# Residual graph layer with edge messages, MLP and weighted neighbour sums

A Trainium2 kernel in raw Bass, and a series of changes to it. Each change is traced through the code, then its result is given.

Each engine runs its own program, and semaphores alone order them. ACT, with statistics from DVE, normalises the nodes chunk by chunk, and SP stores the results in `h_dram` and, scaled, in `acc_dram[0]`. For every supertile of 512 edges, four to a group, SP loads `ea` and node rows into `hwin`, PE picks rows with one-hot products, DVE adds them, ACT applies the Relu, PE merges, and Pool scatters the sums into the four tables `acc_dram` with an accumulating DMA. Pool and DVE then add the four tables into `nodes`, and PE, ACT, DVE and Pool run the normalised MLP as a pipeline over chunks of seven nodes per partition. A last pass gathers MLP rows by source on Pool, weights them on ACT, sums them per destination window on PE and DVE, and adds them to `X`.

## The inputs

The reference program's inputs, by name, type and shape:

~~~text
x: float32 [12500, 128]
src: int32 [200000]
dst: int32 [200000]
edge_attr_128: float32 [200000, 128]
edge_weight: float32 [200000]
L0_gnn_eps: float32 [1]
L0_gnn_W1: float32 [128, 256]
L0_gnn_b1: float32 [256]
L0_gnn_gamma: float32 [256]
L0_gnn_beta: float32 [256]
L0_gnn_W2: float32 [256, 128]
L0_gnn_b2: float32 [128]
~~~

## The kernel

This version passes the check below. Parts that the changes do not touch are left out, as marked.

~~~python
from contextlib import ExitStack
import concourse.bass as bass
from concourse import mybir
P = 128
D = 128
H = 256
TILES = 4
SUPER = P * TILES
SUPERS = 4
GROUP = SUPER * SUPERS
WIN = 64
CHUNK = 7
TURN = -1
MOMENTS = 1
SECOND = CHUNK + 4
MOMENTS2 = SECOND + 1
H2 = MOMENTS2 + CHUNK
SUM_AHEAD = -3
LN_EPS = 1e-5
ALU = mybir.AluOpType
ACT = mybir.ActivationFunctionType
AX_X = mybir.AxisListType.X
F32 = mybir.dt.float32
BF16 = mybir.dt.bfloat16
I32 = mybir.dt.int32
def build(nc, x, src, dst, edge_attr, edge_weight, eps, W1, b1, gamma, beta, W2, b2, out):
    N = x.shape[0]
    E = src.shape[0]
    NJ = -(-N // P)
    NP = NJ * P
    full_parts, rest_nodes = N // NJ, N % NJ
    DUMP = NP
# ... lines 33 to 36 left out
    G = E // GROUP
# ... lines 38 to 41 left out
    ROWS = G + 1
    assert ROWS <= P
    widths = [P] * SUPERS
    def view_nodes(t):
        return t.rearrange("(p j) d -> p (j d)", j=NJ)
    def started(value):
        return not isinstance(value, int) or value > 0
    with ExitStack() as ctx:
        def dram(name, shape, dt):
            return nc.dram_tensor(name, shape, dt).ap()
        def sb(name, shape, dt=F32):
            return ctx.enter_context(nc.sbuf_tensor(name, shape, dt))
        def sem(name):
            return ctx.enter_context(nc.semaphore(name))
# ... lines 56 to 59 left out
        X = sb("X", [P, NJ * D])
# ... lines 61 to 102 left out
        def area(words, restart=False):
            if restart:
                place[0] = 0
            a = arena[:, place[0]:place[0] + words]
            place[0] += words
            assert place[0] <= arena_words
            return a
# ... lines 110 to 145 left out
        bank = [ctx.enter_context(nc.psum_tensor(f"bank{b}", [P, 512], F32)) for b in range(8)]
# ... lines 147 to 156 left out
        REL_MADE, WAY_OUT_MADE, FLAG_MADE, ROWS_MADE, PARTS_MADE = 2, 6, 8, 12, 19
        way_out_turned = sem("way_out_turned")
        flag_spread = sem("flag_spread")
        h_made = sem("h_made")
        eps1_ready = sem("eps1_ready")
        eh_ready = sem("eh_ready")
        sums_added = sem("sums_added")
        pool_turns = sem("pool_turns")
        dve_turns = sem("dve_turns")
        rel_cut = sem("rel_cut")
        flag_ready = sem("flag_ready")
        col_turned = sem("col_turned")
        col_ready = sem("col_ready")
        zeros_ready = sem("zeros_ready")
        cleared = sem("cleared")
        ln_stats = sem("ln_stats")
        ln_mv = sem("ln_mv")
        ln_std = sem("ln_std")
        ln_rstd = sem("ln_rstd")
        ln_nmr = sem("ln_nmr")
        h_stored = [sem(f"h_stored{b}") for b in range(2)]
        eh_stored = [sem(f"eh_stored{b}") for b in range(2)]
        ea_landed = [sem(f"ea_landed{c}") for c in range(SUPERS)]
        hwin_landed = [sem(f"hwin_landed{c}") for c in range(SUPERS)]
        dst_spread = sem("dst_spread")
        src_spread = sem("src_spread")
        onehotT_ready = sem("onehotT_ready")
        h_gathered = sem("h_gathered")
        h_added = sem("h_added")
        message_ready = sem("message_ready")
        same_ready = sem("same_ready")
        before_ready = sem("before_ready")
        dump_ready = sem("dump_ready")
        scatter_idx_ready = sem("scatter_idx_ready")
        merged = sem("merged")
        summed_ready = sem("summed_ready")
        scattered = [sem(f"scattered{t}") for t in range(TILES)]
        accs_landed = [sem(f"accs_landed{b}") for b in range(2)]
        pool_summed = sem("pool_summed")
        nodes_ready = sem("nodes_ready")
        nodes_turned = sem("nodes_turned")
        nodesT_ready = sem("nodesT_ready")
        h1_done = sem("h1_done")
        h1_ready = sem("h1_ready")
        mlp_stats = sem("mlp_stats")
        mlp_mv = sem("mlp_mv")
        mlp_std = sem("mlp_std")
        mlp_rstd = sem("mlp_rstd")
        mlp_nmr = sem("mlp_nmr")
        hn_ready = sem("hn_ready")
        hn_turned = sem("hn_turned")
# ... lines 208 to 226 left out
        agg_added = sem("agg_added")
        deg_stored = sem("deg_stored")
        deg_loaded = sem("deg_loaded")
        no_edge_ready = sem("no_edge_ready")
        h2_loaded = [sem(f"h2_loaded{b}") for b in range(4)]
        agg_copied = sem("agg_copied")
        agg_turned = sem("agg_turned")
        agg_out = sem("agg_out")
        own_ready = sem("own_ready")
        result_ready = sem("result_ready")
        stored = sem("stored")
        CONSTS = 11
        CLEARS = TILES + 2 + (TILES - 2) * chunks
        WEIGHTS = 7
        def part_cuts(n):
            cut = n // 16 * 16
            return [(a, b) for a, b in ((0, cut), (cut, n)) if b > a]
        node_cuts = [(a, b, NJ) for a, b in part_cuts(full_parts)]
        if rest_nodes:
            node_cuts.append((full_parts, full_parts + 1, rest_nodes))
        row_cuts = [(a, b, GROUP) for a, b in part_cuts(G)] + [(G, G + 1, rest)]
        def both_ways(eng, program):
            fast = eng.value_load(flag_i[0:1, 0:1], min_val=0, max_val=1)
            with eng.If(fast):
                program(1)
            with eng.Else():
                program(windows)
        def over_groups(eng, group):
            group(0, widths)
            with eng.Fori(1, G) as k:
                group(k, widths)
            group(G, tail)
        def over_chunks(eng, pair):
            pair(0)
            if chunks > 2:
                with eng.Fori(1, chunks // 2) as m:
                    pair(m)
        def over_turns(turn):
            first_pairs = -(-H2 // (2 * CHUNK))
            def run(eng):
                def chunk(m, b):
                    for t in range(CHUNK):
                        turn(m, b, t)
                for q in range(2 * first_pairs):
                    chunk(q // 2, q % 2)
                with eng.Fori(first_pairs, chunks // 2 - 1) as m:
                    chunk(m, 0)
                    chunk(m, 1)
                for q in range(chunks - 2, chunks + -(-H2 // CHUNK)):
                    chunk(q // 2, q % 2)
            return run
        def lagging(turn, lag):
            m, b, t = turn
            chunk, j = divmod(t - lag, CHUNK)
            pair, b = divmod(b + chunk, 2)
            if isinstance(m, int) and not 0 <= 2 * (m + pair) + b < chunks:
                return []
            return [(m + pair, b, j)]
        def number(m, b, j=0):
            return CHUNK * (2 * m + b) + j, (CHUNK * b + j) % 2
        def over_windows(eng, nw, step):
            if nw == 1:
                step(0)
            else:
                with eng.Fori(0, nw) as w:
                    step(w)
        def cols(i):
            return bass.ds(TILES * i, TILES)
        block = ctx.enter_context(nc.Block())
        @block.sync
        def _(sp):
# ... lines 298 to 302 left out
            with nc.allow_non_contiguous_dma(reason="one dst of each supertile, once"):
                nb = -(-E // SUPER)
                sp.dma_start(bases[0:1, 0:nb - 1], dst[0:(nb - 1) * SUPER].rearrange(
                    "(a s e) -> a s e", a=1, e=SUPER)[:, :, 0]).then_inc(idx_loaded, 16)
                sp.dma_start(bases[0:1, nb - 1:nb], dst[(nb - 1) * SUPER:(nb - 1) * SUPER + 1].rearrange(
                    "(a s) -> a s", a=1)).then_inc(idx_loaded, 16)
# ... lines 309 to 316 left out
            for row, of in ((b1_bc, b1), (b2_bc, b2), (eps_col, eps)):
                sp.dma_start(row[:, :], of.rearrange("(a n) -> a n", a=1).to_broadcast(row.shape)).then_inc(
                    weights_loaded, 16)
            sp.wait_ge(zeros_ready, 1)
            for t in range(TILES):
                sp.dma_start(acc_dram[t][DUMP:DUMP + P, :], zeros[:, 0:D]).then_inc(cleared, 16)
            sp.dma_start(h_dram[NP:NP + WIN, :], zeros[0:WIN, 0:D]).then_inc(cleared, 16)
            sp.dma_start(
                acc_dram[1][0:NP, :].rearrange("(p q n) d -> p q (n d)", p=P, q=chunks),
                zeros[:, :].rearrange("p (a n) -> p a n", a=1).to_broadcast([P, chunks, CHUNK * D]),
            ).then_inc(cleared, 16)
            def store_h(m):
                for b in range(2):
                    q = 2 * m + b
                    at = bass.ds(q * CHUNK * D, CHUNK * D)
                    for t in range(2, TILES):
                        sp.dma_start(view_nodes(acc_dram[t][0:NP, :])[:, at], zeros).then_inc(cleared, 16)
                    sp.wait_ge(h_made, q + 1)
                    sp.dma_start(view_nodes(h_dram[0:NP, :])[:, at], h_out[:, b, :]).then_inc(h_stored[b], 16)
                    sp.wait_ge(eh_ready, q + 1)
                    sp.dma_start(view_nodes(acc_dram[0][0:NP, :])[:, at], eh_out[:, b, :]).then_inc(
                        eh_stored[b], 16)
            over_chunks(sp, store_h)
            for b in range(2):
                sp.wait_ge(h_stored[b], 16 * (chunks // 2))
                sp.wait_ge(eh_stored[b], 16 * (chunks // 2))
            sp.wait_ge(cleared, 16 * CLEARS)
            sp.wait_ge(flag_ready, 1)
            sp.wait_ge(prep, PARTS_MADE)
            sp.wait_ge(col_ready, 3 * SUPERS)
            def loads(nw):
                def group(k, parts):
                    for c, n in enumerate(parts):
                        i = SUPERS * k + c
                        if started(k):
                            sp.wait_ge(merged, i - SUPERS + 1)
                        sp.dma_start(ea[0:n, c, :, :], edge_attr[bass.ds(SUPER * i, n * TILES), :].rearrange(
                            "(p t) d -> p t d", t=TILES)).then_inc(ea_landed[c], 16)
                        def window(w):
                            step = i * nw + w
                            last = i - SUPERS + 1 if nw == 1 else step
                            if started(last):
                                sp.wait_ge(h_gathered, last)
                            if nw == 1:
                                base = sp.value_load(bases[0:1, bass.ds(i, 1)], min_val=0, max_val=N - 1)
                            else:
                                base = w * WIN
                            sp.dma_start(hwin[0:WIN, c, :], h_dram[bass.ds(base, WIN), :]).then_inc(
                                hwin_landed[c], 16)
                        over_windows(sp, nw, window)
                over_groups(sp, group)
            both_ways(sp, loads)
            for t in range(TILES):
                sp.wait_ge(scattered[t], 16 * supers)
            def load_accs(m, b):
                q = 2 * m + b
                if started(q - 1):
                    sp.wait_ge(nodes_ready, q - 1)
                for t in range(TILES):
                    sp.dma_start(accs[:, b, t, :], view_nodes(acc_dram[t][0:NP, :])[
                        :, bass.ds(q * CHUNK * D, CHUNK * D)]).then_inc(accs_landed[b], 16)
            def store_h2(m, b):
                q = 2 * m + b
                sp.wait_ge(h2_ready, CHUNK * (q + 1))
                sp.dma_start(view_nodes(h2_dram)[:, bass.ds(q * CHUNK * D, CHUNK * D)], h2_out[:, b, :]).then_inc(
                    h2_stored[b], 16)
            for q in range(6):
# ... lines 384 to 390 left out
            sp.wait_ge(agg_added, 1)
            sp.dma_start(deg_dram.rearrange("(a n) -> a n", a=1), deg[:, 0:NP]).then_inc(deg_stored, 16)
            sp.wait_ge(deg_stored, 16)
            sp.dma_start(deg_nodes[:, :], deg_dram.rearrange("(p j) -> p j", j=NJ)).then_inc(deg_loaded, 16)
            def load_h2(b, q):
                if started(q - 3):
                    sp.wait_ge(result_ready, q - 3)
                sp.dma_start(h2_in[:, b, :, :], h2_dram.rearrange("(p j) d -> p j d", j=NJ)[
                    :, bass.ds(q * CHUNK, CHUNK), :]).then_inc(h2_loaded[b], 16)
            def store_result(m):
                sp.wait_ge(result_ready, 2 * (m + 1))
                at = bass.ds(m * 2 * CHUNK * D, 2 * CHUNK * D)
                for a, b in part_cuts(full_parts):
                    sp.dma_start(out[a * NJ:b * NJ, :].rearrange("(p j) d -> p (j d)", j=NJ)[:, at],
                                 X[a:b, at]).then_inc(stored, 16)
# ... lines 406 to 421 left out
        def _(pool):
            for rows in (dst_i, src_i, w_rows):
                nc.gpsimd.memset(rows, 0).then_inc(idx_zeroed, 1)
            nc.gpsimd.memset(zeros, 0.0).then_inc(zeros_ready, 1)
            nc.gpsimd.memset(ident[:, :], 0.0).then_inc(const_ready, 1)
            nc.gpsimd.memset(earlier[:, :], 1.0).then_inc(const_ready, 1)
            nc.gpsimd.memset(ones[:, :], 1.0).then_inc(const_ready, 1)
            nc.gpsimd.memset(ln_eps[:, :], LN_EPS).then_inc(const_ready, 1)
            nc.gpsimd.iota(lane[:, :], pattern=[[1, WIN]], base=0, channel_multiplier=0,
                           allow_small_or_imprecise_dtypes=True).then_inc(const_ready, 1)
# ... lines 432 to 435 left out
            nc.gpsimd.iota(dump_col[:, :], pattern=[[0, 1]], base=DUMP, channel_multiplier=1,
                           allow_small_or_imprecise_dtypes=True).then_inc(const_ready, 1)
            pool.wait_ge(const_ready, 8)
            nc.gpsimd.affine_select(out=ident[:, :], in_=ident[:, :], compare_op=ALU.not_equal, fill=1.0,
                                    base=0, pattern=[[-1, P]], channel_multiplier=1).then_inc(const_ready, 1)
            nc.gpsimd.affine_select(out=earlier[:, :], in_=earlier[:, :], compare_op=ALU.is_ge, fill=0.0,
                                    base=-1, pattern=[[-1, P]], channel_multiplier=1).then_inc(const_ready, 1)
            pool.wait_ge(const_ready, 10)
            nc.gpsimd.tensor_copy(ident_b[:, :], ident[:, :]).then_inc(const_ready, 1)
            pool.wait_ge(prep, REL_MADE)
            nc.gpsimd.affine_select(out=rel_f, in_=rel_f, compare_op=ALU.is_ge, fill=0.0, base=E - 1,
                                    pattern=[[-1, GROUP]], channel_multiplier=-GROUP).then_inc(rel_cut, 1)
            pool.wait_ge(weights_loaded, 16 * WEIGHTS)
            def add_b2(m):
                for b in range(2):
                    q = 2 * m + b
                    pool.wait_ge(h_made, q + 1)
                    at = bass.ds(q * CHUNK * D, CHUNK * D)
                    nc.gpsimd.tensor_tensor(
                        X[:, at].rearrange("p (j d) -> p j d", d=D), X[:, at].rearrange("p (j d) -> p j d", d=D),
                        b2_bc[:, :].rearrange("p (a d) -> p a d", a=1).to_broadcast([P, CHUNK, D]),
                        ALU.add).then_inc(b2_added, 1)
            over_chunks(pool, add_b2)
            pool.wait_ge(cleared, 16 * CLEARS)
            for b in range(2):
                pool.wait_ge(eh_stored[b], 16 * (chunks // 2))
            def scatter(k, parts):
                for c, n in enumerate(parts):
                    i = SUPERS * k + c
                    pool.wait_ge(scatter_idx_ready, i + 1)
                    pool.wait_ge(summed_ready, i + 1)
                    for t in range(TILES):
                        if started(i):
                            pool.wait_ge(scattered[t], 16 * i)
                        pool.sem_inc(pool_turns, 1)
                        nc.gpsimd.indirect_dma_start(
                            acc_dram[t], bass.IndirectOffsetOnAxis(scatter_idx[0:n, c, t:t + 1], 0),
                            summed[0:n, c % 2, t, :], None, compute_op=ALU.add).then_inc(scattered[t], 16)
            over_groups(pool, scatter)
            def sum_three(m, b):
                q = 2 * m + b
                pool.wait_ge(accs_landed[b], 16 * TILES * (m + 1))
                nc.gpsimd.tensor_tensor(accs[:, b, 2, :], accs[:, b, 2, :], accs[:, b, 3, :], ALU.add).then_inc(
                    pool_summed, 1)
                pool.wait_ge(pool_summed, 2 * q + 1)
                nc.gpsimd.tensor_tensor(accs[:, b, 1, :], accs[:, b, 1, :], accs[:, b, 2, :], ALU.add).then_inc(
                    pool_summed, 1)
            def norm(m, b):
                pool.wait_ge(mlp_nmr, 2 * m + b + 1)
                pool.sem_inc(pool_turns, 1)
                for j in range(CHUNK):
                    nc.gpsimd.tensor_scalar(h1[:, b, j, :], h1[:, b, j, :], rstd[:, b, j:j + 1],
                                            nmr[:, b, j:j + 1], ALU.mult, ALU.add).then_inc(hn_ready, 1)
            sum_three(0, 0)
            sum_three(0, 1)
            sum_three(1, 0)
            with pool.Fori(0, chunks // 2 - 2) as m:
                norm(m, 0)
                sum_three(m + 1, 1)
                norm(m, 1)
                sum_three(m + 2, 0)
            norm(chunks // 2 - 2, 0)
            sum_three(chunks // 2 - 1, 1)
            norm(chunks // 2 - 2, 1)
            for b in range(2):
                norm(chunks // 2 - 1, b)
            for b in range(2):
                pool.wait_ge(h2_stored[b], 16 * (chunks // 2))
            def gathers(nw):
                def group(k, parts):
                    for c, n in enumerate(parts):
                        i = SUPERS * k + c
                        pool.wait_ge(gather_idx_ready, i + 1)
                        if started(i - SUPERS + 1):
                            pool.wait_ge(agg_done, (i - SUPERS + 1) * nw)
                        pool.sem_inc(pool_turns, 1)
                        for t in range(TILES):
                            nc.gpsimd.indirect_dma_start(
                                gathered[0:n, c, t, :], None, h2_dram,
                                bass.IndirectOffsetOnAxis(gather_idx[0:n, c, t:t + 1], 0)).then_inc(gathered_landed[c], 16)
                over_groups(pool, group)
            both_ways(pool, gathers)
            pool.wait_ge(no_edge_ready, 1)
            def own(f, places):
                for b in range(places):
                    q = 4 * f + b
                    pool.wait_ge(h2_loaded[b], 16 * (f + 1))
                    nc.gpsimd.tensor_tensor(
                        h2_in[:, b, :, :], h2_in[:, b, :, :],
                        no_edge[:, bass.ds(q * CHUNK, CHUNK)].rearrange("p (j a) -> p j a", a=1).to_broadcast(
                            [P, CHUNK, D]), ALU.mult).then_inc(own_ready, 1)
# ... lines 527 to 532 left out
        def _(pe):
            pe.wait_ge(const_ready, CONSTS)
            pe.wait_ge(prep, WAY_OUT_MADE)
            nc.tensor.transpose(bank[0][0:1, 0:P], spread[:, 3:4], ident[:, :]).then_inc(way_out_turned, 1)
            pe.wait_ge(prep, FLAG_MADE)
            nc.tensor.matmul(bank[1][:, 0:1], ones[0:1, :], flag_f[:, :], start=True, stop=True).then_inc(
                flag_spread, 1)
            pe.wait_ge(prep, ROWS_MADE)
            n = 0
            for rows in (src_f, rel_f, w_rows):
                for c in range(SUPERS):
                    if n >= 2:
                        pe.wait_ge(col_ready, n - 1)
                    for t in range(TILES):
                        last = nc.tensor.transpose(bank[2 + n % 2][:, t * P:(t + 1) * P],
# ... lines 548 to 550 left out
            pe.wait_ge(flag_ready, 1)
            pe.wait_ge(prep, PARTS_MADE)
            pe.wait_ge(col_ready, 3 * SUPERS)
            def edges(nw):
                def spread_rows(k, c, i):
# ... lines 556 to 570 left out
                    def window(w):
                        step = i * nw + w
                        pe.wait_ge(onehotT_ready, step + 1)
                        pe.wait_ge(hwin_landed[c], 16 * (k * nw + w + 1))
                        last = i - 1 if nw == 1 else step
                        if started(last):
                            pe.wait_ge(h_added, last)
                        for t in range(TILES):
                            mm = nc.tensor.matmul(gath_ps[b][0:n, t * D:(t + 1) * D],
                                                  onehotT[0:WIN, b, t:n * TILES:TILES], hwin[0:WIN, c, :],
                                                  start=True, stop=True)
                        mm.then_inc(h_gathered, 1)
# ... lines 583 to 593 left out
                def group(k, parts, following):
                    for c, n in enumerate(parts):
                        i = SUPERS * k + c
                        ahead = (k, c + 1, parts[c + 1]) if c + 1 < len(parts) else following
                        if ahead:
                            spread_rows(ahead[0], ahead[1], i + 1)
                        merge(c, n, i)
                        if ahead:
                            gather(*ahead, i + 1)
# ... lines 603 to 612 left out
            def turn_nodes(m, b, j):
                n, s = number(m, b, j)
                if j == 0:
                    pe.wait_ge(nodes_ready, 2 * m + b + 1)
                if started(n - 1):
                    pe.wait_ge(nodesT_ready, n - 1)
                nc.tensor.transpose(nodesT_ps[s][:, 0:P], nodes[:, b, j * D:(j + 1) * D],
                                    ident[:, :]).then_inc(nodes_turned, 1)
            def first_product(m, b, j):
                n, s = number(m, b, j)
                pe.wait_ge(nodesT_ready, n + 1)
                if started(n - 1):
                    pe.wait_ge(h1_ready, n - 1)
                nc.tensor.matmul(h1_ps[s][:, 0:H], nodesT[:, s, :], W1_sb[:, :], start=True,
                                 stop=True).then_inc(h1_done, 1)
# ... lines 628 to 657 left out
                def group(k, parts):
                    for c, n in enumerate(parts):
                        i = SUPERS * k + c
                        b = c % 2
                        def window(w):
                            step = i * nw + w
                            pe.wait_ge(weighted, TILES * (i + 1))
                            pe.wait_ge(onehot_ready, step + 1)
                            last = step - 1 if nw == 1 else step
                            if started(last):
                                pe.wait_ge(sums_added, 2 * last)
                            for t in range(TILES):
                                nc.tensor.matmul(agg_ps[b][:, 0:WIN], gathered[0:n, c, t, :], onehot[0:n, b, t, :],
                                                 start=t == 0, stop=t == TILES - 1)
                            for t in range(TILES):
                                mm = nc.tensor.matmul(deg_ps[b][0:1, 0:WIN], ones[0:n, 0:1], onehot[0:n, b, t, :],
                                                      start=t == 0, stop=t == TILES - 1)
                            mm.then_inc(agg_done, 1)
                        over_windows(pe, nw, window)
# ... lines 677 to 691 left out
        def _(act):
            n = 0
            for col in (src_col, rel_col, w_col):
                for c in range(SUPERS):
                    act.wait_ge(col_turned, n + 1)
                    nc.scalar.copy(
                        col[:, :].rearrange("p (k c t) -> p c t k", c=SUPERS, t=TILES)[:, c, :, :],
                        bank[2 + n % 2][:, :].rearrange("p (t k) -> p t k", t=TILES)[:, :, 0:ROWS],
                    ).then_inc(col_ready, 1)
                    n += 1
            act.wait_ge(const_ready, CONSTS)
# ... lines 703 to 707 left out
                    nc.scalar.activation(std[:, b, :], mv[:, b, :, 1], ACT.Sqrt, bias=ln_eps[:, 0:1]).then_inc(
                        ln_std, 1)
                    act.wait_ge(ln_nmr, q + 1)
                    if started(m):
                        act.wait_ge(h_stored[b], 16 * m)
                        act.wait_ge(eh_ready, q - 1)
                    for j in range(CHUNK):
                        last = nc.scalar.activation(h_out[:, b, j * D:(j + 1) * D],
                                                    X[:, bass.ds((q * CHUNK + j) * D, D)], ACT.Relu,
                                                    scale=rstd[:, b, j:j + 1], bias=nmr[:, b, j:j + 1])
                    last.then_inc(h_made, 1)
            over_chunks(act, norm_x)
            act.wait_ge(flag_ready, 1)
            for b in range(2):
                act.wait_ge(h_stored[b], 16 * (chunks // 2))
            def messages(nw):
                def group(k, parts):
                    for c, n in enumerate(parts):
                        i = SUPERS * k + c
                        b = c % 2
                        act.wait_ge(h_added, (i + 1) * nw)
                        nc.scalar.activation(ea[0:n, c, :, :], ea[0:n, c, :, :], ACT.Relu).then_inc(message_ready, 1)
                        act.wait_ge(merged, i + 1)
                        if started(i - 1):
                            for t in range(TILES):
                                act.wait_ge(scattered[t], 16 * (i - 1))
                        nc.scalar.copy(summed[0:n, b, :, :], sum_ps[b][0:n, :].rearrange(
                            "p (t d) -> p t d", t=TILES)).then_inc(summed_ready, 1)
                over_groups(act, group)
            both_ways(act, messages)
            for t in range(TILES):
                act.wait_ge(scattered[t], 16 * supers)
            def turned_nodes(m, b, j):
                n, s = number(m, b, j)
                act.wait_ge(nodes_turned, n + 1)
                if started(n - 1):
                    act.wait_ge(h1_done, n - 1)
                nc.scalar.copy(nodesT[:, s, :], nodesT_ps[s][:, 0:P]).then_inc(nodesT_ready, 1)
# ... lines 746 to 754 left out
            def first_std(m, b):
                act.wait_ge(mlp_mv, number(m, b)[0] + CHUNK)
                nc.scalar.activation(std[:, b, :], mv[:, b, :, 1], ACT.Sqrt, bias=ln_eps[:, 0:1]).then_inc(
                    mlp_std, 1)
            def second_std(m, b):
                act.wait_ge(ln2_mv, number(m, b)[0] + CHUNK)
                nc.scalar.activation(std2[:, :], mv2[:, :, 1], ACT.Sqrt, bias=ln_eps[:, 0:1]).then_inc(ln2_std, 1)
            def make_h2(m, b, j):
# ... lines 763 to 783 left out
            half = aggT_words // 2
            nc.scalar.copy(aggT[:, half:], win_first[:, 0:1].to_broadcast([P, aggT_words - half])).then_inc(
                agg_zeroed, 1)
            turned_nodes(0, 0, 0)
# ... lines 788 to 790 left out
            def index(c, n, i):
                nc.scalar.copy(gather_idx[0:n, c, :], src_col[0:n, cols(i)]).then_inc(gather_idx_ready, 1)
            def weigh(k, parts, following):
                for c, n in enumerate(parts):
                    i = SUPERS * k + c
                    act.wait_ge(gathered_landed[c], 16 * TILES * (k + 1))
                    if c < len(following):
                        index(c, following[c], i + SUPERS)
                    for t in range(TILES):
                        nc.scalar.activation(gathered[0:n, c, t, :], gathered[0:n, c, t, :], ACT.Copy,
                                             scale=w_col[0:n, bass.ds(TILES * i + t, 1)]).then_inc(weighted, 1)
            for c in range(SUPERS):
                index(c, P, c)
# ... lines 804 to 810 left out
            def copies(m):
                for b in range(2):
                    q = 2 * m + b
                    if started(q - 1):
                        act.wait_ge(agg_turned, q - 1)
                    nc.scalar.copy(aggT_chunk[:, b, :, :], sums[:, bass.ds(q * CHUNK, CHUNK), :]).then_inc(
                        agg_copied, 1)
            over_chunks(act, copies)
        @block.vector
        def _(dve):
            done = [0]
            def prep_step(ins):
                ins.then_inc(prep, 1)
                done[0] += 1
                dve.wait_ge(prep, done[0])
            def by_super(rows):
                return rows.rearrange("p (c e) -> p c e", c=SUPERS)
# ... lines 828 to 866 left out
            def norm_x(m):
                for b in range(2):
                    q = 2 * m + b
                    for j in range(CHUNK):
                        nc.vector.bn_stats(stats[:, b, j, :], X[:, bass.ds((q * CHUNK + j) * D, D)]).then_inc(
                            ln_stats, 1)
                    dve.wait_ge(ln_stats, CHUNK * (q + 1))
# ... lines 874 to 885 left out
            def scale_h(b, q, m):
                dve.wait_ge(eps1_ready, 1)
                dve.wait_ge(h_made, q + 1)
                if started(m):
                    dve.wait_ge(eh_stored[b], 16 * m)
                nc.vector.tensor_scalar(eh_out[:, b, :], h_out[:, b, :], eps_col[:, 0:1], None,
                                        ALU.mult).then_inc(eh_ready, 1)
            over_chunks(dve, norm_x)
            scale_h(1, chunks - 1, chunks // 2 - 1)
            dve.wait_ge(flag_ready, 1)
            dve.wait_ge(col_ready, 3 * SUPERS)
            def messages(nw):
                def one_hot(c, n, i, step, w):
                    nc.vector.tensor_scalar(onehotT[0:WIN, c % 2, 0:n * TILES], dst_bc[c % 2][0:WIN, 0:n * TILES],
                                            win_node[0:WIN, bass.ds(w, 1)], None, ALU.is_equal).then_inc(
                                                onehotT_ready, 1)
                def merge_plan(c, n, i):
                    b = c % 2
                    dve.wait_ge(src_spread, i + 1)
                    if started(i - 1):
                        dve.wait_ge(merged, i - 1)
                    nc.vector.tensor_tensor(
                        same[0:n, b, :, 0:n],
# ... lines 909 to 925 left out
                def add_h(c, n, k, i, step):
                    dve.wait_ge(ea_landed[c], 16 * (k + 1))
                    dve.wait_ge(h_gathered, step + 1)
                    if nw > 1 and started(step):
                        dve.wait_ge(h_added, step)
                    nc.vector.tensor_tensor(ea[0:n, c, :, :], ea[0:n, c, :, :], gath_ps[c % 2][0:n, :].rearrange(
                        "p (t d) -> p t d", t=TILES), ALU.add).then_inc(h_added, 1)
                def group(k, parts):
                    for c, n in enumerate(parts):
                        i = SUPERS * k + c
                        dve.wait_ge(dst_spread, i + 1)
                        if nw == 1:
                            one_hot(c, n, i, i, 0)
                            merge_plan(c, n, i)
                            add_h(c, n, k, i, i)
                        else:
                            merge_plan(c, n, i)
                            with dve.Fori(0, nw) as w:
                                one_hot(c, n, i, i * nw + w, w)
                                add_h(c, n, k, i, i * nw + w)
                over_groups(dve, group)
            both_ways(dve, messages)
            for t in range(TILES):
                dve.wait_ge(scattered[t], 16 * supers)
            dve.wait_ge(b2_added, chunks)
            nc.vector.memset(aggT[:, 0:aggT_words // 2], 0.0).then_inc(agg_zeroed, 1)
            def sum_all(m, b):
                dve.wait_ge(pool_summed, 2 * (2 * m + b + 1))
                if started(2 * m + b - 1):
                    dve.wait_ge(nodes_turned, number(m, b)[0] - CHUNK)
                nc.vector.tensor_tensor(nodes[:, b, :], accs[:, b, 0, :], accs[:, b, 1, :], ALU.add).then_inc(
                    nodes_ready, 1)
            def first_product(m, b, j):
                n, s = number(m, b, j)
                dve.wait_ge(h1_done, n + 1)
                if started(n - 2 * CHUNK + 1):
                    dve.wait_ge(hn_turned, n - 2 * CHUNK + 1)
                nc.vector.tensor_tensor(h1[:, b, j, :], h1_ps[s][:, 0:H], b1_bc[:, :], ALU.add).then_inc(h1_ready, 1)
            def first_stats(m, b, j):
                dve.wait_ge(h1_ready, number(m, b, j)[0] + 1)
                nc.vector.bn_stats(stats[:, b, j, :], h1[:, b, j, :]).then_inc(mlp_stats, 1)
            def first_moments(m, b):
                dve.wait_ge(mlp_stats, number(m, b)[0] + CHUNK)
                dve.sem_inc(dve_turns, 1)
                for j in range(CHUNK):
                    nc.vector.bn_aggr(mv[:, b, j, :], stats[:, b, j, :]).then_inc(mlp_mv, 1)
            def first_norm(m, b):
                q = 2 * m + b
                dve.wait_ge(mlp_std, q + 1)
                nc.vector.reciprocal(rstd[:, b, :], std[:, b, :]).then_inc(mlp_rstd, 1)
                dve.wait_ge(mlp_rstd, q + 1)
                nc.vector.scalar_tensor_tensor(out=nmr[:, b, :], in0=mv[:, b, :, 0], scalar=-1.0,
                                               in1=rstd[:, b, :], op0=ALU.mult, op1=ALU.mult).then_inc(mlp_nmr, 1)
            def second_product(m, b, j):
                n, s = number(m, b, j)
                own = X[:, bass.ds(n * D, D)]
                dve.wait_ge(mlp_done, n + 1)
                nc.vector.tensor_tensor(own, own, mlp_ps[s][:, 0:D], ALU.add).then_inc(x1_ready, 1)
            def second_stats(m, b, j):
                n, _ = number(m, b, j)
                dve.wait_ge(x1_ready, n + 1)
                dve.sem_inc(dve_turns, 1)
                nc.vector.bn_stats(stats2[:, j, :], X[:, bass.ds(n * D, D)]).then_inc(ln2_stats, 1)
            def second_moments(m, b):
                dve.wait_ge(ln2_stats, number(m, b)[0] + CHUNK)
                dve.sem_inc(dve_turns, 1)
                for j in range(CHUNK):
                    nc.vector.bn_aggr(mv2[:, j, :], stats2[:, j, :]).then_inc(ln2_mv, 1)
            def second_norm(m, b):
                q = 2 * m + b
                dve.wait_ge(ln2_std, q + 1)
                if started(q - 1):
                    dve.wait_ge(h2_ready, number(m, b)[0] - CHUNK)
                nc.vector.reciprocal(rstd2[:, b, :], std2[:, :]).then_inc(ln2_rstd, 1)
                dve.wait_ge(ln2_rstd, q + 1)
                nc.vector.scalar_tensor_tensor(out=nmr2[:, b, :], in0=mv2[:, :, 0], scalar=-1.0,
                                               in1=rstd2[:, b, :], op0=ALU.mult, op1=ALU.mult).then_inc(ln2_nmr, 1)
            def turn(*at):
# ... lines 1004 to 1009 left out
                for node in lagging(at, 0):
                    first_product(*node)
                for node in lagging(at, SECOND):
                    second_product(*node)
                for chunk in first_whole:
                    first_norm(*chunk)
                for node in lagging(at, 0):
                    first_stats(*node)
                for node in lagging(at, SECOND):
                    second_stats(*node)
                for chunk in second_whole:
                    second_norm(*chunk)
                for m, b, j in lagging(at, SUM_AHEAD):
                    if j == 0:
                        sum_all(m, b)
            sum_all(0, 0)
            over_turns(turn)(dve)
            for b in range(2):
                dve.wait_ge(h2_stored[b], 16 * (chunks // 2))
            dve.wait_ge(agg_zeroed, 2)
            dve.wait_ge(deg_zeroed, 1)
            def one_hot(b, n, rel):
                nc.vector.tensor_tensor(
                    onehot[0:n, b, :, :],
                    lane[0:n, :].rearrange("p (a v) -> p a v", a=1).to_broadcast([n, TILES, WIN]),
                    rel.rearrange("p (t a) -> p t a", a=1).to_broadcast([n, TILES, WIN]),
                    ALU.is_equal).then_inc(onehot_ready, 1)
            def add_sums(b, step, base):
                at = bass.ds(base, WIN)
                dve.wait_ge(agg_done, step + 1)
                if started(step):
                    dve.wait_ge(sums_added, 2 * step)
                nc.vector.tensor_tensor(aggT[:, at], aggT[:, at], agg_ps[b][:, 0:WIN], ALU.add).then_inc(
                    sums_added, 1)
                nc.vector.tensor_tensor(deg[:, at], deg[:, at], deg_ps[b][0:1, 0:WIN], ALU.add).then_inc(
                    sums_added, 1)
            def sums(nw):
                def group(k, parts):
                    for c, n in enumerate(parts):
                        i = SUPERS * k + c
                        if nw == 1:
                            if started(i - 1):
                                dve.wait_ge(agg_done, i - 1)
                            one_hot(c % 2, n, rel_col[0:n, cols(i)])
                            if started(i):
                                add_sums((c - 1) % 2, i - 1, dve.value_load(
                                    bases[0:1, bass.ds(i - 1, 1)], min_val=0, max_val=N - 1))
                        else:
                            with dve.Fori(0, nw) as w:
                                nc.vector.tensor_scalar(rel_win[0:n, :], rel_col[0:n, cols(i)],
                                                        win_first[0:n, bass.ds(w, 1)], None,
                                                        ALU.subtract).then_inc(rel_shifted, 1)
                                dve.wait_ge(rel_shifted, i * nw + w + 1)
                                one_hot(c % 2, n, rel_win[0:n, :])
                                add_sums(c % 2, i * nw + w, w * WIN)
# ... lines 1065 to 1075 left out
            def results(f, places):
                for pair in range(0, places, 2):
                    for b in (pair, pair + 1):
                        q = 4 * f + b
                        dve.wait_ge(agg_turned, q + 1)
                        for j0, j1 in ((0, 4), (4, CHUNK)):
                            own = X[:, bass.ds((q * CHUNK + j0) * D, (j1 - j0) * D)]
                            nc.vector.tensor_tensor(own, own, bank[4 + 2 * (b % 2) + j0 // 4][:, 0:(j1 - j0) * D],
                                                    ALU.add).then_inc(agg_out, 1)
                    for b in (pair, pair + 1):
                        q = 4 * f + b
# ... lines 1087 to 1089 left out
                        nc.vector.tensor_tensor(own, own, h2_in[:, b, :, :].rearrange("p j d -> p (j d)"),
                                                ALU.add).then_inc(result_ready, 1)
            results(0, 4)
            with dve.Fori(1, chunks // 4) as f:
# ... lines 1094 to 1096 left out
_INS = ["x", "src", "dst", "edge_attr_128", "edge_weight", "L0_gnn_eps", "L0_gnn_W1", "L0_gnn_b1",
        "L0_gnn_gamma", "L0_gnn_beta", "L0_gnn_W2", "L0_gnn_b2"]
def kernel(**inputs):
# ... lines 1100 to 1105 left out
    for name in _INS:
        a = _np.ascontiguousarray(inputs[name])
        arrays[f"in_{name}"] = a
        args.append(nc.dram_tensor(f"in_{name}", a.shape, _mybir.dt.from_np(a.dtype), kind="ExternalInput").ap())
    shape = arrays["in_x"].shape
    args.append(nc.dram_tensor("out_0", shape, _mybir.dt.float32, kind="ExternalOutput").ap())
# ... lines 1112 to 1115 left out
~~~

## The check

Each version is built for the chip and then run in the instruction-level simulator with its race detector on. The run must end, and the outputs must be finite and agree with the reference within bounds. A version can fail by a data race (a PSUM bank conflict among them), a semaphore race, a deadlock, NaN or inf, wrong values, a read of memory that it has not written, or a refusal by the build. The simulator fills memory that was never written with NaN and refuses most reads of bytes that still belong to an earlier tile.

## Change 1, to the kernel above

~~~diff
--- before.py
+++ after.py
@@ -15,7 +15,6 @@
 SECOND = CHUNK + 4
 MOMENTS2 = SECOND + 1
 H2 = MOMENTS2 + CHUNK
-SUM_AHEAD = -3
 LN_EPS = 1e-5
 ALU = mybir.AluOpType
 ACT = mybir.ActivationFunctionType
@@ -192,7 +191,8 @@
         summed_ready = sem("summed_ready")
         scattered = [sem(f"scattered{t}") for t in range(TILES)]
         accs_landed = [sem(f"accs_landed{b}") for b in range(2)]
-        pool_summed = sem("pool_summed")
+        pair_summed = sem("pair_summed")
+        first_summed = sem("first_summed")
         nodes_ready = sem("nodes_ready")
         nodes_turned = sem("nodes_turned")
         nodesT_ready = sem("nodesT_ready")
@@ -472,30 +472,33 @@
                             acc_dram[t], bass.IndirectOffsetOnAxis(scatter_idx[0:n, c, t:t + 1], 0),
                             summed[0:n, c % 2, t, :], None, compute_op=ALU.add).then_inc(scattered[t], 16)
             over_groups(pool, scatter)
-            def sum_three(m, b):
+            def sum_all(m, b):
                 q = 2 * m + b
                 pool.wait_ge(accs_landed[b], 16 * TILES * (m + 1))
-                nc.gpsimd.tensor_tensor(accs[:, b, 2, :], accs[:, b, 2, :], accs[:, b, 3, :], ALU.add).then_inc(
-                    pool_summed, 1)
-                pool.wait_ge(pool_summed, 2 * q + 1)
-                nc.gpsimd.tensor_tensor(accs[:, b, 1, :], accs[:, b, 1, :], accs[:, b, 2, :], ALU.add).then_inc(
-                    pool_summed, 1)
+                for t in (0, 2):
+                    nc.gpsimd.tensor_tensor(accs[:, b, t, :], accs[:, b, t, :], accs[:, b, t + 1, :],
+                                            ALU.add).then_inc(pair_summed, 1)
+                pool.wait_ge(pair_summed, 2 * q)
+                if started(q - 1):
+                    pool.wait_ge(nodes_turned, number(m, b)[0] - CHUNK)
+                nc.gpsimd.tensor_tensor(nodes[:, b, :], accs[:, b, 0, :], accs[:, b, 2, :], ALU.add).then_inc(
+                    nodes_ready, 1)
             def norm(m, b):
                 pool.wait_ge(mlp_nmr, 2 * m + b + 1)
                 pool.sem_inc(pool_turns, 1)
                 for j in range(CHUNK):
                     nc.gpsimd.tensor_scalar(h1[:, b, j, :], h1[:, b, j, :], rstd[:, b, j:j + 1],
                                             nmr[:, b, j:j + 1], ALU.mult, ALU.add).then_inc(hn_ready, 1)
-            sum_three(0, 0)
-            sum_three(0, 1)
-            sum_three(1, 0)
+            pool.wait_ge(nodes_ready, 1)
+            sum_all(0, 1)
+            sum_all(1, 0)
             with pool.Fori(0, chunks // 2 - 2) as m:
                 norm(m, 0)
-                sum_three(m + 1, 1)
+                sum_all(m + 1, 1)
                 norm(m, 1)
-                sum_three(m + 2, 0)
+                sum_all(m + 2, 0)
             norm(chunks // 2 - 2, 0)
-            sum_three(chunks // 2 - 1, 1)
+            sum_all(chunks // 2 - 1, 1)
             norm(chunks // 2 - 2, 1)
             for b in range(2):
                 norm(chunks // 2 - 1, b)
@@ -949,11 +952,13 @@
                 dve.wait_ge(scattered[t], 16 * supers)
             dve.wait_ge(b2_added, chunks)
             nc.vector.memset(aggT[:, 0:aggT_words // 2], 0.0).then_inc(agg_zeroed, 1)
-            def sum_all(m, b):
-                dve.wait_ge(pool_summed, 2 * (2 * m + b + 1))
-                if started(2 * m + b - 1):
-                    dve.wait_ge(nodes_turned, number(m, b)[0] - CHUNK)
-                nc.vector.tensor_tensor(nodes[:, b, :], accs[:, b, 0, :], accs[:, b, 1, :], ALU.add).then_inc(
+            def sum_first():
+                dve.wait_ge(accs_landed[0], 16 * TILES)
+                for t in (0, 2):
+                    nc.vector.tensor_tensor(accs[:, 0, t, :], accs[:, 0, t, :], accs[:, 0, t + 1, :],
+                                            ALU.add).then_inc(first_summed, 1)
+                dve.wait_ge(first_summed, 2)
+                nc.vector.tensor_tensor(nodes[:, 0, :], accs[:, 0, 0, :], accs[:, 0, 2, :], ALU.add).then_inc(
                     nodes_ready, 1)
             def first_product(m, b, j):
                 n, s = number(m, b, j)
@@ -1019,10 +1024,7 @@
                     second_stats(*node)
                 for chunk in second_whole:
                     second_norm(*chunk)
-                for m, b, j in lagging(at, SUM_AHEAD):
-                    if j == 0:
-                        sum_all(m, b)
-            sum_all(0, 0)
+            sum_first()
             over_turns(turn)(dve)
             for b in range(2):
                 dve.wait_ge(h2_stored[b], 16 * (chunks // 2))
~~~

The change replaces `sum_three` and the vector engine's `sum_all` by a `sum_all` on Pool, with the first chunk summed by the vector engine in `sum_first`. Two things are to be checked: whether Pool's `nodes_turned` waits in `sum_all` can be met before the `norm` calls that follow them, and whether the `pair_summed` wait of `2 * q` covers both pair sums of chunk `q`.

For q of 2 and more, Pool's `sum_all` waits for `number(m, b)[0] - CHUNK` = 7(q - 1) transposes, all chunks through q - 2, the last user of that half of `nodes`. `sum_all(1, 0)` needs chunk 0 only, which `sum_first` supplies. DVE's `first_product` asks for `hn_turned` only from n = 14, so no `norm` is involved. In the loop `sum_all(m + 1, 1)` needs chunks through 2m + 1, all summed earlier. The last one's products reuse `h1` of chunk 2m - 1, already normed. `norm(m, 1)` waits for `mlp_nmr`, hence for the statistics of chunk 2m + 1, so it comes after those transposes. `sum_all(m + 2, 0)` stands to chunk 2m + 2 and `norm(m + 1, 0)` in the same relation. The waits can be met.

Chunk 0's pairs count on `first_summed`. Pool starts at q = 1 and adds two to `pair_summed` per chunk, so `2 * q` is reached only with both pairs of chunk q complete. `pool.wait_ge(nodes_ready, 1)` puts DVE's count first, so `nodes_ready` q + 1 means chunk q.

Verdict: it passes the check.

Result: the version passed the check.

## Change 2, on top of change 1

~~~diff
--- before.py
+++ after.py
@@ -15,6 +15,7 @@
 SECOND = CHUNK + 4
 MOMENTS2 = SECOND + 1
 H2 = MOMENTS2 + CHUNK
+SUM_AHEAD = -3
 LN_EPS = 1e-5
 ALU = mybir.AluOpType
 ACT = mybir.ActivationFunctionType
@@ -489,7 +490,6 @@
                 for j in range(CHUNK):
                     nc.gpsimd.tensor_scalar(h1[:, b, j, :], h1[:, b, j, :], rstd[:, b, j:j + 1],
                                             nmr[:, b, j:j + 1], ALU.mult, ALU.add).then_inc(hn_ready, 1)
-            pool.wait_ge(nodes_ready, 1)
             sum_all(0, 1)
             sum_all(1, 0)
             with pool.Fori(0, chunks // 2 - 2) as m:
~~~

The change removes Pool's wait on `nodes_ready` ahead of `sum_all(0, 1)` and defines the constant `SUM_AHEAD` again. Two things are to be checked: whether a `nodes_ready` count of 1 always means that `sum_first` has written `nodes[:, 0, :]` when `turn_nodes` reads it, and whether `load_accs` refills `accs[:, 0]` only after `sum_first` has read it.

Two engines raise `nodes_ready`: DVE once in `sum_first`, Pool once per `sum_all`. `sum_all(0, 1)` waits for `accs_landed[1]` at 64 and `pair_summed` at 2. At q = 1 `started(q - 1)` is false, so it has no `nodes_turned` wait either. With `pool.wait_ge(nodes_ready, 1)` gone, no line puts its increment behind that of `sum_first`, which itself stands behind DVE's `scattered` and `b2_added` waits. For chunk 0 `turn_nodes` waits for `nodes_ready` 1. Pool alone can supply that count while `nodes[:, 0, :]` is still unwritten, so a count of 1 does not always mean `sum_first`.

At q = 2 `load_accs` waits for `nodes_ready` 1 and then refills `accs[:, 0]`. Pool's increment can release SP while `sum_first` is still reading that half. Even when DVE counts first, Pool's step from 1 to 2 is not ordered after SP's wait, so either update can meet it: a semaphore race, and a real one between unsynchronised engines.

The version it starts from builds without `SUM_AHEAD`, so defining it alters nothing.

Verdict: it fails with a semaphore race.

Result: the version failed with a semaphore race.

~~~text
SemaphoreRace: Pool (I-1206) increments semaphore 158:nodes_ready from 1 to 2 and is not ordered after SP (I-661)'s wait for it >= 1, which can be met by DVE (I-6322) (incremented it to 1) and also by this update: on hardware the wait may pass after either.
~~~

## Change 3, to the kernel above

~~~diff
--- before.py
+++ after.py
@@ -329,8 +329,6 @@
                 for b in range(2):
                     q = 2 * m + b
                     at = bass.ds(q * CHUNK * D, CHUNK * D)
-                    for t in range(2, TILES):
-                        sp.dma_start(view_nodes(acc_dram[t][0:NP, :])[:, at], zeros).then_inc(cleared, 16)
                     sp.wait_ge(h_made, q + 1)
                     sp.dma_start(view_nodes(h_dram[0:NP, :])[:, at], h_out[:, b, :]).then_inc(h_stored[b], 16)
                     sp.wait_ge(eh_ready, q + 1)
~~~

The change removes from `store_h` the DMAs that write `zeros` to the node rows of `acc_dram[2]` and `acc_dram[3]`. Two things are to be checked: whether `cleared` still reaches the `16 * CLEARS` that SP and Pool wait for, and whether the node rows of `acc_dram[2]` and `acc_dram[3]` hold zeros before `scatter` adds to them.

`CLEARS` is still `TILES + 2 + (TILES - 2) * chunks`, that is 6 + 2 · chunks. The clears left are four of the `DUMP` rows, one of the rows of `h_dram` from `NP` on, and one of the node rows of `acc_dram[1]`: six DMAs of 16, or 96. The deleted lines gave two more per chunk over all chunks, so `cleared` ends 32 · chunks short.

SP stops at `sp.wait_ge(cleared, 16 * CLEARS)`, ahead of `both_ways(sp, loads)`, and issues no load of `ea` or `hwin`. PE's first `window` needs `hwin_landed[0]` at 16, DVE's `add_h` needs `ea_landed[0]` at 16, and ACT's `messages` needs `h_added`, which `add_h` raises. Pool stops at its own wait on `cleared`, ahead of `scatter`. Every clear that remains is issued before SP's wait, so nothing can raise the count past 96 and the engines stand still.

The node rows of `acc_dram[2]` and `acc_dram[3]` now receive no zeros, as the `DUMP` clears cover only rows `DUMP:DUMP + P`. This second fault is not reached: `scatter` and `load_accs` both lie behind waits that never pass.

Verdict: it deadlocks.

Result: the version deadlocked.

~~~text
DeadlockException: Deadlock detected!
simulate(): machine quiescent with 34 timeline(s) still parked — deadlock:
  core 0 I-129: parked on SemWait { wait: SyncWait { sync_type: semaphore, id: 120, ant_name: Some("cleared"), wait_mode: sem_ge_imm, wait_value: Some(544), wait_reg: None }, receive_overhead_ns: 0 }
  core 0 I-1850: parked on DeviceAcquire { device: Engine { engine: PE, component: WAIT_STAGE }, role: OTHER, parts: DeviceParts { mask: 65535, mode: 0 } }
  core 0 I-1850: parked on SemWait { wait: SyncWait { sync_type: semaphore, id: 134, ant_name: Some("hwin_landed0"), wait_mode: sem_ge_imm, wait_value: Some(16), wait_reg: None }, receive_overhead_ns: 29 }
  core 0 I-1851: parked on DeviceAcquire { device: Engine { engine: PE, component: WAIT_STAGE }, role: OTHER, parts: DeviceParts { mask: 65535, mode: 0 } }
[cut]
~~~

## Change 4, on top of change 1

~~~diff
--- before.py
+++ after.py
@@ -168,6 +168,7 @@
         col_ready = sem("col_ready")
         zeros_ready = sem("zeros_ready")
         cleared = sem("cleared")
+        late_cleared = sem("late_cleared")
         ln_stats = sem("ln_stats")
         ln_mv = sem("ln_mv")
         ln_std = sem("ln_std")
@@ -236,7 +237,7 @@
         result_ready = sem("result_ready")
         stored = sem("stored")
         CONSTS = 11
-        CLEARS = TILES + 2 + (TILES - 2) * chunks
+        CLEARS, LATE_CLEARS = TILES + 2, (TILES - 2) * chunks // 2
         WEIGHTS = 7
         def part_cuts(n):
             cut = n // 16 * 16
@@ -329,29 +330,31 @@
                 for b in range(2):
                     q = 2 * m + b
                     at = bass.ds(q * CHUNK * D, CHUNK * D)
-                    for t in range(2, TILES):
-                        sp.dma_start(view_nodes(acc_dram[t][0:NP, :])[:, at], zeros).then_inc(cleared, 16)
                     sp.wait_ge(h_made, q + 1)
                     sp.dma_start(view_nodes(h_dram[0:NP, :])[:, at], h_out[:, b, :]).then_inc(h_stored[b], 16)
                     sp.wait_ge(eh_ready, q + 1)
                     sp.dma_start(view_nodes(acc_dram[0][0:NP, :])[:, at], eh_out[:, b, :]).then_inc(
                         eh_stored[b], 16)
             over_chunks(sp, store_h)
+            sp.wait_ge(prep, PARTS_MADE)
+            sp.wait_ge(col_ready, 3 * SUPERS)
+            def load_ea(c, n, k, i):
+                if started(k):
+                    sp.wait_ge(merged, i - SUPERS + 1)
+                sp.dma_start(ea[0:n, c, :, :], edge_attr[bass.ds(SUPER * i, n * TILES), :].rearrange(
+                    "(p t) d -> p t d", t=TILES)).then_inc(ea_landed[c], 16)
+            for c in range(SUPERS):
+                load_ea(c, P, 0, c)
             for b in range(2):
                 sp.wait_ge(h_stored[b], 16 * (chunks // 2))
-                sp.wait_ge(eh_stored[b], 16 * (chunks // 2))
             sp.wait_ge(cleared, 16 * CLEARS)
             sp.wait_ge(flag_ready, 1)
-            sp.wait_ge(prep, PARTS_MADE)
-            sp.wait_ge(col_ready, 3 * SUPERS)
             def loads(nw):
                 def group(k, parts):
                     for c, n in enumerate(parts):
                         i = SUPERS * k + c
                         if started(k):
-                            sp.wait_ge(merged, i - SUPERS + 1)
-                        sp.dma_start(ea[0:n, c, :, :], edge_attr[bass.ds(SUPER * i, n * TILES), :].rearrange(
-                            "(p t) d -> p t d", t=TILES)).then_inc(ea_landed[c], 16)
+                            load_ea(c, n, k, i)
                         def window(w):
                             step = i * nw + w
                             last = i - SUPERS + 1 if nw == 1 else step
@@ -460,6 +463,7 @@
             for b in range(2):
                 pool.wait_ge(eh_stored[b], 16 * (chunks // 2))
             def scatter(k, parts):
+                first_two = isinstance(k, int) and k == 0
                 for c, n in enumerate(parts):
                     i = SUPERS * k + c
                     pool.wait_ge(scatter_idx_ready, i + 1)
~~~

The change removes the clears from `store_h`, lowers `CLEARS`, adds the names `late_cleared`, `LATE_CLEARS` and `first_two`, and issues the first `ea` loads earlier, without SP's `eh_stored` wait. Two things are to be checked: whether the node rows of `acc_dram[2]` and `acc_dram[3]` are zeroed before `scatter` adds to them, and whether the bytes of `ea` are free when the early loads start.

In the version it starts from, `store_h` wrote `zeros` to the node rows of `acc_dram[2]` and `acc_dram[3]`, two DMAs per chunk. The clears left cover the `DUMP` rows of all tables, the end rows of `h_dram` and the node rows of `acc_dram[1]`; `acc_dram[0]` gets `eh_out`. The diff names `late_cleared`, `LATE_CLEARS` and `first_two` but issues no DMA and steers no scatter with them. `CLEARS` is 6 and six DMAs give 96, so SP and Pool pass their `cleared` waits.

`scatter` then adds with `compute_op=ALU.add` into `acc_dram[t]` for `t` 2 and 3. The simulator fills unwritten memory with NaN, so rows with edges become NaN plus a sum, still NaN, and the other rows stay NaN. `load_accs` carries a chunk of `acc_dram[2]`, 128 partitions by 896 values, into `accs`, and every value of it is NaN.

The early `ea` loads stand behind `prep`, `col_ready` at 12 and all waits of `store_h`, and `if started(k)` keeps the first group from loading twice. They write no table, so they neither cause nor mend this.

Verdict: it produces NaN or inf.

Result: the version produced NaN or inf.

~~~text
NonfiniteError: acc_scratch2 has 114688 nan elements, 100%
~~~
